# A change to a kernel

A Trainium2 kernel in raw Bass. Each change is traced through the code before it is run; then its result is given, and at the end why.

## The inputs

From the reference program:

~~~python
kernel_name = 'mk_recurrent_d1_jaxref_r8_1667d9'
~~~

The reference program's inputs, by name, type and shape:

~~~text
L0_attn_hidden_states: float32 [2, 1024, 256]
L0_attn_in_proj_w: float32 [1344, 256]
L0_attn_conv_w: float32 [768, 4]
L0_attn_conv_b: float32 [768]
L0_attn_dt_bias: float32 [64]
L0_attn_A_log: float32 [64]
L0_attn_D: float32 [64]
L0_attn_norm_w: float32 [512]
L0_attn_out_proj_w: float32 [256, 512]
L0_ffn_router_w: float32 [256, 8]
L0_ffn_gate_w: float32 [8, 256, 512]
L0_ffn_up_w: float32 [8, 256, 512]
L0_ffn_down_w: float32 [8, 512, 256]
~~~

## The kernel

This version passes the check below. Parts that the changes do not touch are left out, as marked.

~~~python
from contextlib import ExitStack
import concourse.bass as bass
import numpy as np
from concourse import mybir
FP32 = mybir.dt.float32
I32 = mybir.dt.int32
U32 = mybir.dt.uint32
ALU = mybir.AluOpType
ACT = mybir.ActivationFunctionType
AX = mybir.AxisListType
P = 128
BATCH, SEQ, DM = 2, 1024, 256
DIN, HEADS, HD, NST, KC = 512, 64, 8, 128, 4
EXPERTS, DFF = 8, 512
EPS = 1e-5
TOK = BATCH * SEQ
TILES = TOK // P
TB = SEQ // P
GT = 4
GROUPS = TILES // GT
GW = GT * P
QB = TB // GT
DK = DM // P
# ... lines 24 to 32 stand in the diff
RW = HEADS + EXPERTS
XW = DM + 2
OW = DM + 1
# ... lines 36 to 61 stand in the diff
        lambda u: np.log1p(u) / u, LOG1P_DEGREE, domain=[0, 1])
    lead = cheb.convert(kind=np.polynomial.Polynomial, domain=[0, 1], window=[0, 1]).coef[-1]
    roots = [r for r in cheb.roots() if r.imag > 0]
    assert len(roots) == FACTORS and lead > 0
    return [(s ** 0.5, -s ** 0.5 * r.real, s * r.imag ** 2)
            for r, s in zip(roots, [lead] + [1.0] * (FACTORS - 1))]
# ... lines 68 to 75 stand in the diff
    for u in range(TB):
        t = first + u
        conv = []
        if u < GT or not last:
            blocks = ORDER[cut[u % GT]:cut[u % GT + 1]]
            conv = [("conv", t // GT + 1, i) for i in blocks] + [("flush", t // GT + 1, blocks[-1])]
        ahead = u + 1 < TB or not last
# ... lines 83 to 89 stand in the diff
        steps += [("tail", t - 1, 0)] * (u > 0)
# ... lines 91 to 97 stand in the diff
    out, place, a, d = [], {}, 3 * GROUPS, 0
    for kind, t, i in steps:
        place[kind, t, i] = (a, d)
        out.append((kind, t, i, a, d))
        a, d = a + CHUNKS[kind][0], d + CHUNKS[kind][1]
    return out, place, a, d
def mixer_moe_kernel(nc, x_in, w_main, w_dr, conv_c, head_v, norm_c, w_out, w_gate, w_up, w_down,
                     consts, out):
    STEPS, AT, A_END, D_END = schedule()
    FIRST = STEPS.index(("pair", 0, 0, *AT["pair", 0, 0]))
    A_P1 = 3 * GROUPS
# ... lines 109 to 114 stand in the diff
    o_tiles = o_dram[0:TOK, :].rearrange("(t p) d -> p t d", p=P)
    with ExitStack() as ctx:
        def sb(name, cols, dt=FP32):
            return ctx.enter_context(nc.sbuf_tensor(name, [P, cols], dt))
        def sem(name):
            return ctx.enter_context(nc.semaphore(name))
        CONST = sb("CONST", N_CONST * P)[:, :].rearrange("p (m t) -> p m t", m=N_CONST)
        W_MAIN = sb("W_MAIN", DK * 2 * (DIN + P))[:, :].rearrange("p (k n) -> p k n", k=DK)
        W_DR = sb("W_DR", DK * RW)[:, :].rearrange("p (k n) -> p k n", k=DK)
        CONVC = sb("CONVC", XB * 5)[:, :].rearrange("p (b j) -> p b j", j=5)
# ... lines 125 to 128 left out
        DT = sb("DT", TILES * HEADS)
# ... lines 130 to 134 left out
        EA = sb("EA", HEADS)
        ZERO = sb("ZERO", XW)[:, :]
        ARENA_COLS = 41740
        ARENA = sb("ARENA", ARENA_COLS)
# ... lines 139 to 142 left out
        def part(cols):
            at = place[0]
            place[0] += cols
            assert place[0] <= ARENA_COLS, place[0]
            return ARENA[:, at:at + cols]
# ... lines 148 to 150 left out
        CTERM = part(XB * (KC - 1)).rearrange("p (b j) -> p b j", b=XB)
        XBC, GATE = [], []
        for _ in range(2):
            XBC.append(part(XB * GW).rearrange("p (b t) -> p b t", b=XB))
            GATE.append(part(HB * GW).rearrange("p (b t) -> p b t", b=HB))
# ... lines 156 to 182 stand in the diff
        SPQ = part(FACTORS * GT * HEADS).rearrange("p (f c) -> p f c", f=FACTORS)
        SPB = part(FACTORS)
        place[0] = conv_end
        X = part(TILES * XW).rearrange("p (t d) -> p t d", d=XW)
        XN = X
# ... lines 188 to 208 left out
        FX = [part(XW) for _ in range(FXN)]
# ... lines 210 to 225 left out
        def sems(names):
            return [sem(n) for n in names.split()]
        a_written, a_moved, d_written, d_moved = sems("a_written a_moved d_written d_moved")
        dve_chain, sp_chain, spq_made, spb_made = sems("dve_chain sp_chain spq_made spb_made")
        x_loaded = [sem(f"x_loaded{g}") for g in range(GROUPS)]
        ident_in, consts_in, w_loaded, iota_made, zero_made, slots_zeroed = sems(
            "ident_in consts_in w_loaded iota_made zero_made slots_zeroed")
        var_ready, rstd_ready, xn_ready, xn_kept = sems("var_ready rstd_ready xn_ready xn_kept")
        abs_ready, u_ready, ea_ready, da_ready, sig_ready, hot_ready = sems(
            "abs_ready u_ready ea_ready da_ready sig_ready hot_ready")
        v_ready, routed, scattered, w_out_scaled, taps_halved = sems(
# ... lines 237 to 245 stand in the diff
        fx_loaded = [sem(f"fx_loaded{i}") for i in range(FXN)]
        fxt_full, fxt_ready, fg_full, fu_full, ft_ready, fa_ready, fh_ready, fht_full, fht_ready, fy_full = sems(
            "fxt_full fxt_ready fg_full fu_full ft_ready fa_ready fh_ready fht_full fht_ready fy_full")
        tz_ready, fy_ready, token_kept, prod_made, z_made = sems("tz_ready fy_ready token_kept prod_made z_made")
        rows_made, rn_var, rn_ready, z_stored = sems("rows_made rn_var rn_ready z_stored")
        zg_loaded = [sem(f"zg_loaded{i}") for i in range(FXN)]
        z_scattered = sems("z_scattered0 z_scattered1")
        block = ctx.enter_context(nc.Block())
# ... lines 254 to 267 stand in the diff
            return BD[n % RING_D]
        def a_of(kind, t, j=0):
            return AT[kind, t, 0][0] + j + 1
        def d_of(kind, t, j=0):
            return AT[kind, t, 0][1] + j + 1
        def conv_of(q, i):
            return AT["conv", q, i][1] + 1
# ... lines 275 to 281 left out
        def cols_of(t):
            return slice((t % GT) * P, (t % GT + 1) * P)
        def heads_of(ap, t, n=1):
            return ap[:, t * HEADS:(t + n) * HEADS]
        def load_expert(e):
            signal = expert_loaded[e]
            nc.sync.dma_start(WEXP[:, e, 0:DK * DFF].rearrange("p (k n) -> p k n", k=DK),
                            w_gate[e].rearrange("(k p) n -> p k n", p=P)).then_inc(signal, 16)
            nc.sync.dma_start(WEXP[:, e, DK * DFF:2 * DK * DFF].rearrange("p (k n) -> p k n", k=DK),
                            w_up[e].rearrange("(k p) n -> p k n", p=P)).then_inc(signal, 16)
            nc.sync.dma_start(WEXP[:, e, 2 * DK * DFF:].rearrange("p (k n) -> p k n", k=KF),
                            w_down[e].rearrange("(k p) n -> p k n", p=P)).then_inc(signal, 16)
        @block.sync
        def _(sp):
# ... lines 296 to 303 left out
            sp.dma_start(HEADV[:, :], head_v[0:1, :].to_broadcast([P, 3 * HEADS])).then_inc(consts_in, 16)
            for r in range(2):
                sp.dma_start(DPART[r * HEADS:(r + 1) * HEADS, :],
                             head_v[:, V_D:V_D + HEADS].rearrange("o h -> h o")).then_inc(consts_in, 16)
            sp.dma_start(CONVC, conv_c.rearrange("p (b j) -> p b j", j=KC + 1)).then_inc(consts_in, 16)
            sp.dma_start(NORMC[:, :], norm_c).then_inc(consts_in, 16)
            sp.dma_start(W_OUT, w_out.rearrange("(b p) n -> p b n", p=P)).then_inc(consts_in, 16)
            sp.dma_start(W_MAIN, w_main.rearrange("(k p) n -> p k n", p=P)).then_inc(w_loaded, 16)
            sp.wait_ge(zero_made, 1)
            for par, unused in enumerate((ZERO, ZERO1)):
                n = (NT + 1 - par) // 2
                sp.dma_start(xs_tiles[:, par::2, :], unused.unsqueeze(1).to_broadcast([P, n, XW])).then_inc(slots_zeroed, 16)
# ... lines 316 to 331 stand in the diff
            for e in range(EARLY):
                count_expert(e)
            for par in range(2):
                sp.wait_ge(o_stored[par], 16 * (TILES // 2))
            for e in range(EARLY, EXPERTS):
# ... lines 337 to 339 left out
            def load_x(k, slot):
                sp.wait_ge(fh_ready, k - (FXN - 1))
                sp.dma_start(FX[slot].unsqueeze(1), xs_tiles[:, bass.ds(k, 1), :]).then_inc(fx_loaded[slot], 16)
# ... lines 343 to 349 left out
            rows = TOK // GROUPS
# ... lines 351 to 354 left out
        def _(pool):
# ... lines 356 to 371 left out
            for g in range(GROUPS):
                pool.wait_ge(var_ready, g + 1)
                nc.gpsimd.tensor_tensor(out=RS[:, g * GT:(g + 1) * GT], in0=VE[:, g * GT:(g + 1) * GT],
                                        in1=MHALF[:, 0:GT], op=ALU.pow).then_inc(rstd_ready, 1)
            pool.wait_ge(routed, 1)
            pool.wait_ge(slots_zeroed, 32)
            pool.wait_ge(xn_kept, GROUPS)
            for t in range(TILES):
                pool.indirect_dma_start(
                    out=xs_dram, out_offset=bass.IndirectOffsetOnAxis(ap=POS[:, t:t + 1], axis=0),
                    in_=XN[:, t, :], in_offset=None).then_inc(scattered, 16)
# ... lines 383 to 412 stand in the diff
                        out=Y[par], in0=XBC[q % 2][:, 0:HB, cols_of(t)],
                        in1=ETS[par].unsqueeze(1).to_broadcast([P, HB, P]), op=ALU.mult).then_inc(y0_ready, 1)
                    if t > 0:
                        pool.wait_ge(d_moved, d_of("mid", t - 1, NEW))
                    if u == 0:
                        zero = ZERO[:, 0:DM].unsqueeze(1).to_broadcast([P, DIN // DM, DM])
                        nc.gpsimd.tensor_tensor(out=S1.rearrange("p (r d) -> p r d", d=DM), in0=zero, in1=zero,
                                                op=ALU.add).then_inc(s1_ready, 1)
# ... lines 421 to 456 left out
        def _(act):
            for g in range(GROUPS):
                par = g % 2
                for h in range(2):
# ... lines 461 to 463 left out
                    for c in range(2):
                        at = g * GW + (2 * h + c) * P
# ... lines 466 to 478 left out
            nc.scalar.activation(SIG.rearrange("p (t e) -> p t e", e=EXPERTS),
                                 DTR.rearrange("p (t c) -> p t c", c=RW)[:, :, HEADS:], ACT.Exp,
                                 scale=-1.0).then_inc(sig_ready, 1)
            def conv_tanh(q, i):
                blk, bank = i - HB, bank_of_d(AT["conv", q, i][1])
                act.wait_ge(taps_done, nth_acc(q, i))
                nc.scalar.activation(bank[:, :], XBC[q % 2][:, blk, :], ACT.Tanh).then_inc(tanh_done, 1)
            def softplus_squares(g):
                if g > 0:
                    act.wait_ge(sp_chain, (g - 1) * SP_OPS + FACTORS)
                for f in range(FACTORS):
                    ins = nc.scalar.activation(SPQ[:, f, :], heads_of(DA, g * GT, GT), ACT.Square,
                                               scale=FACTOR[f][0], bias=SPB[:, f:f + 1])
                ins.then_inc(spq_made, 1)
            def act_step(kind, t, i, a, d):
                par = t % 2
                if kind == "conv":
                    q, blk, bank = t, i - HB, bank_of_d(d)
# ... lines 497 to 501 left out
                    act.wait_ge(d_written, d + 1)
                    if i < HB:
                        nc.scalar.activation(GATE[q % 2][:, i, :], bank[:, :], ACT.Tanh, scale=0.5).then_inc(tanh_done, 1)
                    else:
                        ins = nc.scalar.activation(XBC[q % 2][:, blk, :], bank[:, :], ACT.Identity,
                                                   scale=CONVC[:, blk, KC - 1:KC], bias=CONVC[:, blk, KC:KC + 1])
                        if q % QB == 0:
                            ins = nc.scalar.activation(HIST[:, blk, :], bank[:, GW - (KC - 1):GW], ACT.Copy)
                        ins.then_inc(acc_made, 1)
                        if prev is not None:
                            conv_tanh(q, prev)
                if kind == "flush" and i >= HB:
# ... lines 514 to 552 stand in the diff
                if kind == "norm":
                    act.wait_ge(hg_ready, t + 1)
                    if t > 1:
                        act.wait_ge(a_moved, a_of("tail", t - 2))
                    nc.scalar.activation(SQ[par], HG[par], ACT.Square).then_inc(sq_made, 1)
                if kind == "tail":
                    act.wait_ge(a_written, a + 1)
                    if t > 1:
                        act.wait_ge(o_stored[par], 16 * (t // 2))
                    nc.scalar.activation(O[par], bank_of_a(a)[:, 0:OW], ACT.Copy).then_inc(a_moved, 1)
# ... lines 563 to 612 left out
        def _(pe):
# ... lines 614 to 631 left out
            def bank_a(n):
                pe.wait_ge(a_moved, n - RING_A + 1)
                return bank_of_a(n)
            def bank_d(n):
                if n >= RING_D:
                    pe.wait_ge(d_moved, n - RING_D + 1)
                return bank_of_d(n)
            def pe_step(kind, t, i, a, d):
                par, q, u = t % 2, t // GT, t % TB
                if kind == "rank":
# ... lines 642 to 644 left out
                    nc.tensor.matmul(bank[:, TE:2 * TE], lhsT=CONST[:, C_ONE, :], rhs=HOT, start=True,
                                     stop=True).then_inc(a_written, 1)
                if kind == "conv":
                    bank = bank_d(d)
                    for k in range(DK):
                        ins = nc.tensor.matmul(
                            bank[:, :], lhsT=W_MAIN[:, k, i * P:(i + 1) * P],
                            rhs=XNT[:, k, t * GW:(t + 1) * GW], start=(k == 0), stop=(k == DK - 1))
# ... lines 653 to 671 stand in the diff
                        ins = nc.tensor.transpose(bank[:, blk * P:(blk + 1) * P], XBC[q % 2][:, blk, cols_of(t)], ident())
# ... lines 673 to 698 stand in the diff
                        pe.wait_ge(s1_ready, t + 1)
                    else:
                        pe.wait_ge(d_moved, d_of("mid", t - 1, NEW))
                    for blk in range(HB):
                        ins = nc.tensor.matmul(bank[:, blk * P:(blk + 1) * P], lhsT=state[:, blk * P:(blk + 1) * P],
                                               rhs=XBC[q % 2][:, HB + 1, cols_of(t)], start=True, stop=True)
# ... lines 705 to 712 stand in the diff
                    if t == 0:
                        pe.wait_ge(w_out_scaled, 1)
                    pe.wait_ge(hg_ready, t + 1)
                    for blk in range(HB):
                        nc.tensor.matmul(bank[:, 0:DM], lhsT=HG[par][:, blk, :], rhs=W_OUT[:, blk, :],
                                         start=(blk == 0), stop=(blk == HB - 1))
                    pe.wait_ge(sq_made, t + 1)
# ... lines 720 to 722 left out
                    ins.then_inc(a_written, 1)
# ... lines 724 to 731 left out
            def turn(k, par, slot, loads):
# ... lines 733 to 766 left out
            with pe.Fori(0, (NT - 3) // FXN) as i:
                for j in range(FXN):
                    k, par, slot = i * FXN + (2 + j), j % 2, (3 + j) % FXN
# ... lines 770 to 781 left out
        def _(dve):
# ... lines 783 to 787 left out
            def tt(out, a, b, op):
                return nc.vector.tensor_tensor(out=out, in0=a, in1=b, op=op)
# ... lines 790 to 839 left out
            rank = AT["rank", 0, 0][0]
# ... lines 841 to 874 left out
            def softplus(g, k):
                dt, u = heads_of(DT, g * GT, GT), heads_of(DA, g * GT, GT)
                if k == 0:
                    dve.wait_ge(spq_made, g + 1)
                else:
                    dve.wait_ge(sp_chain, g * SP_OPS + k)
                if k < FACTORS:
                    ins = nc.vector.scalar_tensor_tensor(out=SPP, in0=SPQ[:, k, :], scalar=FACTOR[k][2],
                                                         in1=u if k == 0 else SPP, op0=ALU.add, op1=ALU.mult)
                else:
# ... lines 885 to 894 stand in the diff
                if n < SP_OPS:
                    softplus(0, n)
                elif n < SP_OPS + 2:
                    rates(n - SP_OPS)
# ... lines 899 to 909 left out
            def taps(q, i, d):
                blk, bank = i - HB, bank_of_d(d)
# ... lines 912 to 927 left out
            def conv_silu(q, i):
                bank = bank_of_d(AT["conv", q, i][1])
                dve.wait_ge(tanh_done, nth_tanh(q, i))
                if i < HB:
                    half, other, to = GATE[q % 2][:, i, :], bank[:, :], GATE[q % 2][:, i, :]
                else:
                    half, other, to = bank[:, :], XBC[q % 2][:, i - HB, :], XBC[q % 2][:, i - HB, :]
                nc.vector.scalar_tensor_tensor(out=to, in0=half, scalar=1.0, in1=other,
                                               op0=ALU.add, op1=ALU.mult).then_inc(d_moved, 1)
            def dve_step(kind, t, i, a, d):
# ... lines 938 to 947 left out
                if kind == "flush":
                    conv_silu(t, i)
                if kind == "head":
                    dve.wait_ge(d_written, d + 1)
# ... lines 952 to 1022 stand in the diff
                    tt(S, bank_of_d(d + NEW)[:, :], S1, ALU.add).then_inc(d_moved, 1)
                    dve.wait_ge(d_moved, d + NEW)
                    dve.wait_ge(d_moved, conv_of(q, HB - 1))
                    if t > 1:
                        dve.wait_ge(a_moved, a_of("tail", t - 2))
                        dve.wait_ge(sq_made, t - 1)
                    tt(HG[par], Y[par], GATE[q % 2][:, :, cols_of(t)], ALU.mult).then_inc(hg_ready, 1)
# ... lines 1030 to 1047 left out
            def expert_output(k, par):
                slot = k % FXN
# ... lines 1050 to 1067 left out
def kernel(**inputs):
# ... lines 1069 to 1076 left out
    conv = np.concatenate([get("L0_attn_conv_w"), get("L0_attn_conv_b")[:, None]], axis=1)
    conv = np.concatenate([by_p(conv[:DIN]), conv[DIN:]])
# ... lines 1079 to 1098 left out
~~~

## The check

Each version is built for the chip and then run in the instruction-level simulator with its race detector on. The run must end, and the outputs must be finite and agree with the reference within bounds. A version can fail by a data race, a semaphore race, a deadlock, NaN or inf, wrong values, a read of memory that it has not written, or a refusal by the build. The simulator fills memory that was never written with NaN and refuses most reads of bytes that still belong to an earlier tile.

## Change 1, to the kernel above

~~~diff
--- before.py
+++ after.py
@@ -24,9 +24,10 @@
 HB = DIN // P
 XB = HB + 2
 LEVELS = 7
-SUF, NEXT = LEVELS - 1, LEVELS
-SLOTS = NEXT + 1
+PAIRS = LEVELS // 2
+TOP, SUF = PAIRS, PAIRS + 1
 XSLOTS = SUF + 1
+RW_X = DIN + HEADS
 KF = DFF // P
 NT = TILES + EXPERTS - 1
 WE = DK * DFF * 2 + KF * DM
@@ -36,26 +37,30 @@
 ZW = OW + DM
 FXN = 4
 RING_A, RING_D = 3, 5
-C_ID, C_SUM, C_ONE, C_TRI, C_SHIFT = 0, 1, SLOTS + 1, SLOTS + 2, SLOTS + 3
-C_MASK = C_SHIFT + 1
-C_REACH = C_MASK + LEVELS - 1
-N_CONST = C_REACH + 4
+C_ID, C_SUM, C_ONE, C_TRI = 0, 1, XSLOTS + 1, XSLOTS + 2
+C_MASK = C_TRI + 1
+C_REACH = C_MASK + PAIRS + 1
+N_CONST = C_REACH + 5
 V_BIAS, V_ALOG, V_D = 0, HEADS, 2 * HEADS
 LOG1P_DEGREE = 8
 FACTORS = LOG1P_DEGREE // 2
+def times(lev, bit):
+    return [t for t in range(P) if (t >> lev) & 1 == bit]
 def constant_matrices():
     k, t = np.arange(P)[:, None], np.arange(P)[None, :]
-    mats = [k == t]
-    reach = []
-    for lev in range(1, LEVELS):
-        same = (k >> lev) == (t >> lev)
-        mats.append(same & np.where((t >> lev) & 1, k <= t, k > t))
-        reach.append((same & (k <= t))[:, (np.arange(P) >> lev) & 1 == 1])
-    mats += [k > t, k == t + 1, k >= 0 * t, k < t, t == k + 1]
-    for lev in range(1, LEVELS):
-        mats.append(((k >> lev) & 1 == 0) & ((t >> lev) & 1 == 1) & ((k >> lev + 1) == (t >> lev + 1)))
-    reach = np.concatenate([*reach, k <= t], axis=1)
-    mats += np.split(reach, 4, axis=1)
+    within, masks, reach = [], [], []
+    for j in range(PAIRS):
+        lev = np.repeat([2 * j, 2 * j + 1], P // 2)
+        source, target = (np.array(times(2 * j, bit) + times(2 * j + 1, bit)) for bit in (0, 1))
+        within.append((k >> lev == source >> lev) & (k > source))
+        masks.append((lev[:, None] == lev) & (source[:, None] >> lev + 1 == target >> lev + 1))
+    top = LEVELS - 1
+    within += [(k >> top == t >> top) & (k > t), k > t]
+    masks.append((k >> top == 0) & (t >> top == 1))
+    for lev in [*range(1, LEVELS), LEVELS, 0, 0]:
+        of = np.arange(P) if lev == LEVELS else np.array(times(lev, 1))
+        reach.append((k >> lev == of >> lev) & (k <= of))
+    mats = [k == t, *within, k >= 0 * t, k < t, *masks, *np.split(np.concatenate(reach, axis=1), 5, axis=1)]
     return np.stack([m.astype(np.float32) for m in mats], axis=1)
 def log1p_factors():
     cheb = np.polynomial.chebyshev.Chebyshev.interpolate(
@@ -68,8 +73,9 @@
 BLOCKS = HB + XB
 CUT = [0, 2, 5, 8]
 CHUNKS = {"rank": (1, 0), "conv": (0, 1), "flush": (0, 0), "pair": (3, 0), "head": (1, 1), "norm": (0, 0),
-          "mid": (0, 5), "turn": (2, 0), "tail": (1, 0)}
+          "sort": (0, 0), "mid": (0, PAIRS + 3), "turn": (1, 0), "tail": (1, 0)}
 ORDER = [*range(HB, BLOCKS), *range(HB)]
+SORT_AT = 2
 def steps_of(first, last):
     cut = CUT + [BLOCKS]
     steps = []
@@ -83,7 +89,10 @@
         if ahead:
             steps += [("pair", t + 1, 0)] * (u % 2) + [("head", t + 1, 0)]
         early = u + 1 < TB
-        steps += conv[:-1] * early + [("norm", t - 1, 0)] * (u > 0) + conv[-1:] * early + [("mid", t, 0)]
+        steps += conv[:-1] * early + [("norm", t - 1, 0)] * (u > 0) + conv[-1:] * early
+        if u % GT == SORT_AT and conv:
+            steps.append(("sort", t // GT + 1, 0))
+        steps.append(("mid", t, 0))
         if ahead:
             steps.append(("turn", t + 1, 0))
         steps += conv * (not early)
@@ -91,7 +100,8 @@
     return steps + [("norm", first + TB - 1, 0), ("tail", first + TB - 1, 0)]
 def schedule():
     first = [("conv", 0, i) for i in ORDER]
-    steps = first[:3] + [("rank", 0, 0)] + first[3:] + [("flush", 0, ORDER[-1]), ("pair", 0, 0), ("head", 0, 0),
+    steps = first[:3] + [("rank", 0, 0)] + first[3:8] + [("sort", 0, 0)] + first[8:] + [
+        ("flush", 0, ORDER[-1]), ("pair", 0, 0), ("head", 0, 0),
                                                         ("turn", 0, 0)]
     for b in range(BATCH):
         steps += steps_of(b * TB, b == BATCH - 1)
@@ -109,6 +119,7 @@
     FACTOR = [tuple(float(v) for v in f) for f in log1p_factors()]
     x_dram = x_in.rearrange("(t p) d -> p t d", p=P)
     xs_dram = nc.dram_tensor("x_by_expert", [NT * P, XW], FP32).ap()
+    xr_dram = nc.dram_tensor("source_rows", [TILES, P, RW_X], FP32).ap()
     z_dram = nc.dram_tensor("final_rows", [TOK + 2, DM], FP32).ap()
     o_dram = nc.dram_tensor("mixer_rows", [TOK + 2, ZW], FP32).ap()
     xs_tiles = xs_dram.rearrange("(t p) d -> p t d", p=P)
@@ -156,27 +167,24 @@
             if len(GATE) == 1:
                 part(max(0, FXN * XW + EARLY * WE - place[0]))
         conv_end = place[0]
-        XS = [part(XSLOTS * DIN).rearrange("p (l c) -> p l c", l=XSLOTS) for _ in range(2)]
-        E = part(SLOTS * P).rearrange("p (l c h) -> p l c h", l=SLOTS, c=2)
+        XS = [part(XSLOTS * RW_X).rearrange("p (l c) -> p l c", l=XSLOTS) for _ in range(2)]
+        E = part(XSLOTS * P).rearrange("p (l c h) -> p l c h", l=XSLOTS, c=2)
         ETOT = [part(P).rearrange("p (c h) -> p c h", c=2) for _ in range(2)]
         E2 = [part(XSLOTS * HEADS).rearrange("p (l h) -> p l h", l=XSLOTS) for _ in range(2)]
-        GM = [part((LEVELS - 1) * P).rearrange("p (l t) -> p l t", l=LEVELS - 1) for _ in range(2)]
-        GD = [part(2) for _ in range(2)]
-        GJUNK = part(2 * P)
+        GM = [part((PAIRS + 1) * P).rearrange("p (l t) -> p l t", l=PAIRS + 1) for _ in range(2)]
+        GD = [part(1) for _ in range(2)]
+        GJUNK = part(P)
+        BC = part(2 * PAIRS * GW).rearrange("p (w j c n) -> p w j c n", w=2, j=PAIRS, c=GT)
         W0 = [part(P) for _ in range(2)]
-        W1 = [part(P) for _ in range(2)]
-        ET = [part(DIN) for _ in range(2)]
-        ETN = [part(P) for _ in range(2)]
+        ET = [part((LEVELS + 2) * 64) for _ in range(4)]
         ETS = [part(P) for _ in range(2)]
-        DAR = [part(4 * HEADS).rearrange("p (c r h) -> p c r h", c=2, r=2) for _ in range(2)]
+        DAR = [part(2 * HEADS) for _ in range(2)]
         Y = [part(DIN).rearrange("p (b t) -> p b t", b=HB) for _ in range(2)]
-        PR = part(DIN // 2)
         HG = [part(DIN).rearrange("p (b t) -> p b t", b=HB) for _ in range(2)]
         SQ = [part(DIN).rearrange("p (b t) -> p b t", b=HB) for _ in range(2)]
         S = part(DIN)
         S1 = part(DIN)
         BT = [part(P) for _ in range(2)]
-        XT = [part(DIN) for _ in range(2)]
         O = [part(OW) for _ in range(2)]
         ZERO1 = part(XW)
         SPP = part(GT * HEADS)
@@ -237,9 +245,11 @@
             "v_ready routed scattered w_out_scaled taps_halved")
         acc_made, taps_done, tanh_done, carry_chain, conv_chain = sems(
             "acc_made taps_done tanh_done carry_chain conv_chain")
-        e2_ready, x_scaled, s1_ready, y0_ready = sems("e2_ready x_scaled s1_ready y0_ready")
-        gd_ready, w0_ready, w1_ready, hg_ready, sq_made, p_chain, y_chain = sems(
-            "gd_ready w0_ready w1_ready hg_ready sq_made p_chain y_chain")
+        e2_ready, x_scaled, s1_ready, y0_ready, bc_sorted, rows_out = sems(
+            "e2_ready x_scaled s1_ready y0_ready bc_sorted rows_out")
+        rows_in = sems("rows_in0 rows_in1")
+        gd_ready, w0_ready, hg_ready, sq_made, p_chain, y_chain = sems(
+            "gd_ready w0_ready hg_ready sq_made p_chain y_chain")
         o_stored = sems("o_stored0 o_stored1")
         expert_loaded = [sem(f"expert_loaded{e}") for e in range(EXPERTS)]
         experts_in = sem("experts_in")
@@ -254,14 +264,11 @@
         SP_OPS = FACTORS + 1
         def ident():
             return CONST[:, C_ID, :]
-        def odd(ap, lev):
+        def bit(ap, lev, value):
             m = 1 << lev
-            if len(ap.shape) == 2:
-                return ap.rearrange("p (q o m) -> p q o m", o=2, m=m)[:, :, 1, :]
-            return ap.rearrange("p b (q o m) -> p b q o m", o=2, m=m)[:, :, :, 1, :]
+            return ap.rearrange("p b (q o m) -> p b q o m", o=2, m=m)[:, :, :, value, :]
         BX, BG, BU, BH = ([BANKS[i], BANKS[4 + i]] for i in range(4))
-        Z_CHUNKS = (LEVELS - 1) // 2
-        OFF, NEW = Z_CHUNKS, Z_CHUNKS + 1
+        OFF, NEW = PAIRS + 1, PAIRS + 2
         def bank_of_a(n):
             return BA[n % RING_A]
         def bank_of_d(n):
@@ -316,16 +323,33 @@
             sp.dma_start(o_dram[0:TOK, OW:ZW], x_in).then_inc(rows_made, 16)
             sp.dma_start(o_dram[TOK:TOK + 2, 0:OW], ZERO[0:2, 0:OW]).then_inc(rows_made, 16)
             sp.dma_start(o_dram[TOK:TOK + 2, OW:ZW], ZERO[0:2, 0:DM]).then_inc(rows_made, 16)
-            for t in range(TILES):
-                sp.wait_ge(a_moved, a_of("tail", t))
-                sp.dma_start(o_tiles[:, t:t + 1, 0:OW], O[t % 2].unsqueeze(1)).then_inc(o_stored[t % 2], 16)
-                if t == TB + GT:
-                    sp.wait_ge(hg_ready, TB + GT)
-                    sp.wait_ge(scattered, 16 * TILES)
-                    for k in range(FXN):
-                        sp.dma_start(FX[k].unsqueeze(1), xs_tiles[:, k:k + 1, :]).then_inc(fx_loaded[k], 16)
+            def sort_rows(t):
+                par = t % 2
+                sp.wait_ge(a_moved, a_of("head", t))
+                sp.dma_start(xr_dram[t], XS[par][:, SUF, :]).then_inc(rows_out, 16)
+                sp.wait_ge(rows_out, 16 * (t + 1))
+                for j in range(PAIRS):
+                    if t > 1:
+                        sp.wait_ge(d_moved, d_of("mid", t - 2, 1 + j))
+                    for half in range(2):
+                        rows = xr_dram[t].rearrange("(q o m) c -> q o m c", o=2, m=1 << 2 * j + half)[:, 0, :, :]
+                        sp.dma_start(XS[par][half * 64:half * 64 + 64, j, :], rows).then_inc(rows_in[par], 16)
+            def sp_step(kind, t, i, a, d):
+                if kind == "head":
+                    sort_rows(t)
+                    if t == TB + GT + 1:
+                        sp.wait_ge(hg_ready, TB + GT)
+                        sp.wait_ge(scattered, 16 * TILES)
+                        for k in range(FXN):
+                            sp.dma_start(FX[k].unsqueeze(1), xs_tiles[:, k:k + 1, :]).then_inc(fx_loaded[k], 16)
                     for e in range(EARLY):
-                        load_expert(e)
+                        if min(TB + GT + 1 + e, TILES - 1) == t:
+                            load_expert(e)
+                if kind == "tail":
+                    sp.wait_ge(a_moved, a_of("tail", t))
+                    sp.dma_start(o_tiles[:, t:t + 1, 0:OW], O[t % 2].unsqueeze(1)).then_inc(o_stored[t % 2], 16)
+            for s in STEPS[FIRST:]:
+                sp_step(*s)
             def count_expert(e):
                 sp.wait_ge(expert_loaded[e], 3 * 16)
                 sp.sem_inc(experts_in, 1)
@@ -383,30 +407,40 @@
             pool.wait_ge(scattered, 16 * TILES)
             pool.wait_ge(da_ready, 1)
             def sources(t):
-                par = t % 2
+                par, first = t % 2, t - t % 2
                 if t > 1:
                     pool.wait_ge(x_scaled, (t - 1) * XSLOTS)
-                pool.wait_ge(a_moved, a_of("pair", t - par, 1))
+                def scaled(rows, out_slot, in_slot):
+                    nc.gpsimd.tensor_tensor(
+                        out=XS[par][rows, out_slot, 0:DIN].rearrange("p (a h) -> p a h", a=HD),
+                        in0=E2[par][rows, out_slot, :].unsqueeze(1).to_broadcast([rows.stop, HD, HEADS]),
+                        in1=XS[par][rows, in_slot, 0:DIN].rearrange("p (a h) -> p a h", a=HD),
+                        op=ALU.mult).then_inc(x_scaled, 1)
+                pool.wait_ge(a_moved, a_of("pair", first, 1))
                 nc.gpsimd.tensor_tensor(
-                    out=E2[par], in0=E[:, 0:XSLOTS, par, :],
-                    in1=heads_of(DT, t).unsqueeze(1).to_broadcast([P, XSLOTS, HEADS]), op=ALU.mult).then_inc(e2_ready, 1)
-                pool.wait_ge(e2_ready, t + 1)
+                    out=E2[par][:, TOP:, :], in0=E[:, TOP:, par, :],
+                    in1=heads_of(DT, t).unsqueeze(1).to_broadcast([P, 2, HEADS]), op=ALU.mult).then_inc(e2_ready, 1)
+                pool.wait_ge(e2_ready, 2 * t + 1)
                 pool.wait_ge(a_moved, a_of("head", t))
-                for slot in range(XSLOTS):
-                    if t > 1:
-                        chunk = slot // 2 if slot < SUF else NEW
-                        pool.wait_ge(d_moved, d_of("mid", t - 2, chunk))
-                    nc.gpsimd.tensor_tensor(
-                        out=XS[par][:, slot, :].rearrange("p (a h) -> p a h", a=HD),
-                        in0=E2[par][:, slot, :].unsqueeze(1).to_broadcast([P, HD, HEADS]),
-                        in1=XT[par].rearrange("p (a h) -> p a h", a=HD), op=ALU.mult).then_inc(x_scaled, 1)
+                if t > 1:
+                    pool.wait_ge(d_moved, d_of("mid", t - 2))
+                scaled(slice(0, 64), TOP, SUF)
+                pool.wait_ge(rows_in[par], 16 * 2 * PAIRS * (t // 2 + 1))
+                nc.gpsimd.tensor_tensor(
+                    out=E2[par][:, 0:PAIRS, :], in0=E[:, 0:PAIRS, par, :], in1=XS[par][:, 0:PAIRS, DIN:],
+                    op=ALU.mult).then_inc(e2_ready, 1)
+                pool.wait_ge(e2_ready, 2 * t + 2)
+                for j in range(PAIRS):
+                    scaled(slice(0, P), j, j)
+                pool.wait_ge(x_scaled, t * XSLOTS + 1)
+                scaled(slice(0, P), SUF, SUF)
             def pool_step(kind, t, i, a, d):
                 par = t % 2
                 if kind == "head" and t == 0:
                     sources(0)
                 if kind == "mid":
                     q, u = t // GT, t % TB
-                    pool.wait_ge(a_moved, a_of("turn", t, 1))
+                    pool.wait_ge(a_moved, a_of("turn", t))
                     if t > 1:
                         pool.wait_ge(hg_ready, t - 1)
                     nc.gpsimd.tensor_tensor(
@@ -514,39 +548,58 @@
                     conv_tanh(t, i)
                 if kind == "pair":
                     if t > 0:
-                        act.wait_ge(e2_ready, t)
-                        act.wait_ge(w1_ready, t)
-                    for j in range(2):
-                        act.wait_ge(a_written, a + j + 1)
-                        nc.scalar.activation(E[:, 4 * j:4 * j + 4, :, :],
-                                             bank_of_a(a + j)[:, :].rearrange("p (l c h) -> p l c h", c=2, h=HEADS),
-                                             ACT.Exp).then_inc(a_moved, 1)
-                    act.wait_ge(a_written, a + 3)
+                        act.wait_ge(e2_ready, 2 * t)
+                    act.wait_ge(a_written, a + 1)
+                    nc.scalar.activation(E[:, 0:4, :, :],
+                                         bank_of_a(a)[:, :].rearrange("p (l c h) -> p l c h", c=2, h=HEADS),
+                                         ACT.Exp).then_inc(a_moved, 1)
+                    act.wait_ge(a_written, a + 2)
+                    bank = bank_of_a(a + 1)
                     if t > 3:
                         act.wait_ge(s1_ready, t - 2)
-                    nc.scalar.activation(ETOT[t // 2 % 2], bank_of_a(a + 2)[:, 0:P].rearrange("p (c h) -> p c h", c=2),
-                                         ACT.Exp).then_inc(a_moved, 1)
+                        act.wait_ge(hg_ready, t - 2)
+                    nc.scalar.activation(E[:, SUF, :, :], bank[:, 0:P].rearrange("p (c h) -> p c h", c=2), ACT.Exp)
+                    nc.scalar.activation(ETOT[t // 2 % 2], bank[:, P:2 * P].rearrange("p (c h) -> p c h", c=2), ACT.Exp)
+                    def spread(columns, source):
+                        for c in range(2):
+                            for r in range(2):
+                                ins = nc.scalar.activation(ET[(t + c) % 4][r * HEADS:(r + 1) * HEADS, columns],
+                                                           source[c * HEADS:(c + 1) * HEADS, :], ACT.Exp)
+                        ins.then_inc(a_moved, 1)
+                    spread(slice(0, 64), bank[:, 2 * P:2 * P + 64])
+                    act.wait_ge(a_written, a + 3)
+                    spread(slice(64, 64 + DIN), bank_of_a(a + 2)[:, :])
+                if kind == "sort":
+                    q = t
+                    act.wait_ge(d_moved, conv_of(q, HB + 1 + HB))
+                    if q > 0:
+                        act.wait_ge(d_written, d_of("head", q * GT - 1))
+                    for w in range(2):
+                        for lev in range(2 * PAIRS):
+                            at = lev % 2 * 64
+                            ins = nc.scalar.activation(
+                                BC[:, w, lev // 2, :, at:at + 64].rearrange("p c (q m) -> p c q m", m=1 << lev),
+                                bit(XBC[q % 2][:, HB + w, :].rearrange("p (c n) -> p c n", c=GT), lev, w), ACT.Copy)
+                    ins.then_inc(bc_sorted, 1)
                 if kind == "head":
                     if t > 1:
-                        act.wait_ge(x_scaled, (t - 1) * XSLOTS)
+                        act.wait_ge(d_moved, d_of("mid", t - 2, NEW))
+                    if t == 0:
+                        act.wait_ge(scattered, 16 * TILES)
+                    nc.scalar.activation(XS[par][:, SUF, DIN:], heads_of(DT, t), ACT.Copy)
                     act.wait_ge(a_written, a + 1)
-                    nc.scalar.activation(XT[par], bank_of_a(a)[:, :], ACT.Copy).then_inc(a_moved, 1)
-                    act.wait_ge(gd_ready, 2 * t + 2)
+                    nc.scalar.activation(XS[par][:, SUF, 0:DIN], bank_of_a(a)[:, :], ACT.Copy).then_inc(a_moved, 1)
+                    act.wait_ge(gd_ready, t + 1)
                     if t > 1:
-                        act.wait_ge(a_moved, a_of("turn", t - 2, 1))
+                        act.wait_ge(a_moved, a_of("turn", t - 2))
                     nc.scalar.activation(W0[par].rearrange("p (r h) -> p r h", r=2),
                                          heads_of(DT, t).unsqueeze(1).to_broadcast([P, 2, HEADS]), ACT.Copy,
-                                         scale=GD[par][:, 0:1]).then_inc(w0_ready, 1)
+                                         scale=GD[par]).then_inc(w0_ready, 1)
                 if kind == "turn":
-                    if t > 1:
-                        act.wait_ge(hg_ready, t - 1)
                     act.wait_ge(a_written, a + 1)
-                    nc.scalar.activation(ET[par], bank_of_a(a)[:, :], ACT.Exp).then_inc(a_moved, 1)
-                    act.wait_ge(a_written, a + 2)
-                    bank = bank_of_a(a + 1)
+                    bank = bank_of_a(a)
                     nc.scalar.activation(BT[par], bank[:, 0:P], ACT.Copy)
-                    nc.scalar.activation(ETN[par], bank[:, P:2 * P], ACT.Copy)
-                    nc.scalar.activation(ETS[par], bank[:, 2 * P:3 * P], ACT.Identity,
+                    nc.scalar.activation(ETS[par], bank[:, P:2 * P], ACT.Identity,
                                          bias=DPART[:, 0:1]).then_inc(a_moved, 1)
                     if t % GT == 0 and t + GT < TILES:
                         softplus_squares(t // GT + 1)
@@ -653,19 +706,27 @@
                     ins.then_inc(d_written, 1)
                 if kind == "pair":
                     pe.wait_ge(da_ready, t // 2 + 1)
-                    da = DAR[t // 2 % 2][:, :, 0, :]
-                    for j in range(2):
-                        bank = bank_a(a + j)
-                        for slot in range(4 * j, 4 * j + 4):
-                            ins = nc.tensor.matmul(bank[:, (slot % 4) * P:(slot % 4 + 1) * P],
-                                                   lhsT=CONST[:, C_SUM + slot, :], rhs=da, start=True, stop=True)
-                        ins.then_inc(a_written, 1)
-                    nc.tensor.matmul(bank_a(a + 2)[:, 0:P], lhsT=CONST[:, C_ONE, :], rhs=da, start=True,
-                                     stop=True).then_inc(a_written, 1)
+                    da = DAR[t // 2 % 2]
+                    def sums(bank, at, stationary, moving, cols):
+                        return nc.tensor.matmul(bank[:, at:at + cols], lhsT=stationary, rhs=moving, start=True, stop=True)
+                    bank = bank_a(a)
+                    for slot in range(4):
+                        ins = sums(bank, slot * P, CONST[:, C_SUM + slot, :], da, P)
+                    ins.then_inc(a_written, 1)
+                    bank = bank_a(a + 1)
+                    sums(bank, 0, CONST[:, C_SUM + SUF, :], da, P)
+                    sums(bank, P, CONST[:, C_ONE, :], da, P)
+                    sums(bank, 2 * P, da, CONST[:, C_REACH + 4, 0:64], 64).then_inc(a_written, 1)
+                    sums(bank_a(a + 2), 0, da, CONST[:, C_REACH:C_REACH + 4, :].rearrange("p m t -> p (m t)"),
+                         4 * P).then_inc(a_written, 1)
                 if kind == "head":
                     pe.wait_ge(d_moved, conv_of(q, BLOCKS - 1))
+                    pe.wait_ge(bc_sorted, q + 1)
                     bank = bank_d(d)
-                    nc.tensor.matmul(bank[:, 0:P], lhsT=XBC[q % 2][:, HB, cols_of(t)],
+                    for j in range(PAIRS):
+                        nc.tensor.matmul(bank[:, j * P:(j + 1) * P], lhsT=BC[:, 0, j, t % GT, :],
+                                         rhs=BC[:, 1, j, t % GT, :], start=True, stop=True)
+                    nc.tensor.matmul(bank[:, PAIRS * P:], lhsT=XBC[q % 2][:, HB, cols_of(t)],
                                      rhs=XBC[q % 2][:, HB + 1, cols_of(t)], start=True, stop=True).then_inc(d_written, 1)
                     bank = bank_a(a)
                     for blk in range(HB):
@@ -673,26 +734,26 @@
                     ins.then_inc(a_written, 1)
                 if kind == "turn":
                     bank = bank_a(a)
-                    nc.tensor.matmul(bank[:, :], lhsT=DAR[t // 2 % 2][:, par, :, :].rearrange("p r h -> p (r h)"),
-                                     rhs=CONST[:, C_REACH:C_REACH + 4, :].rearrange("p m t -> p (m t)"),
-                                     start=True, stop=True).then_inc(a_written, 1)
-                    bank = bank_a(a + 1)
                     nc.tensor.transpose(bank[:, 0:P], XBC[q % 2][:, HB, cols_of(t)], ident())
-                    pe.wait_ge(w1_ready, t + 1)
-                    nc.tensor.transpose(bank[:, P:2 * P], W1[par], ident())
                     pe.wait_ge(w0_ready, t + 1)
-                    nc.tensor.transpose(bank[:, 2 * P:3 * P], W0[par], ident()).then_inc(a_written, 1)
+                    nc.tensor.transpose(bank[:, P:2 * P], W0[par], ident()).then_inc(a_written, 1)
                 if kind == "mid":
-                    for lev in range(1, LEVELS):
-                        if lev % 2 == 1:
-                            bank = bank_d(d + lev // 2)
-                        pe.wait_ge(x_scaled, t * XSLOTS + lev)
+                    pe.wait_ge(d_moved, d_of("head", t))
+                    bank = bank_d(d)
+                    pe.wait_ge(x_scaled, t * XSLOTS + 1)
+                    for blk in range(HB):
+                        ins = nc.tensor.matmul(bank[:, blk * 64:(blk + 1) * 64],
+                                               lhsT=XS[par][0:64, TOP, blk * P:(blk + 1) * P],
+                                               rhs=GM[par][0:64, TOP, 64:], start=True, stop=True)
+                    ins.then_inc(d_written, 1)
+                    for j in range(PAIRS):
+                        bank = bank_d(d + 1 + j)
+                        pe.wait_ge(x_scaled, t * XSLOTS + 2 + j)
                         for blk in range(HB):
-                            at = ((lev - 1) % 2) * HB * 64 + blk * 64
-                            ins = nc.tensor.matmul(bank[:, at:at + 64], lhsT=XS[par][:, lev - 1, blk * P:(blk + 1) * P],
-                                                   rhs=odd(GM[par][:, lev - 1, :], lev), start=True, stop=True)
-                        if lev % 2 == 0:
-                            ins.then_inc(d_written, 1)
+                            ins = nc.tensor.matmul(bank[:, blk * P:(blk + 1) * P],
+                                                   lhsT=XS[par][:, j, blk * P:(blk + 1) * P],
+                                                   rhs=GM[par][:, j, :], start=True, stop=True)
+                        ins.then_inc(d_written, 1)
                     bank = bank_d(d + OFF)
                     state = S1 if u == 0 else S
                     if u == 0:
@@ -705,8 +766,8 @@
                     ins.then_inc(d_written, 1)
                     bank = bank_d(d + NEW)
                     pe.wait_ge(x_scaled, (t + 1) * XSLOTS)
-                    pe.wait_ge(a_moved, a_of("turn", t, 1))
-                    nc.tensor.matmul(bank[:, :], lhsT=BT[par], rhs=XS[par][:, SUF, :], start=True,
+                    pe.wait_ge(a_moved, a_of("turn", t))
+                    nc.tensor.matmul(bank[:, :], lhsT=BT[par], rhs=XS[par][:, SUF, 0:DIN], start=True,
                                      stop=True).then_inc(d_written, 1)
                 if kind == "tail":
                     bank = bank_a(a)
@@ -885,10 +946,9 @@
                     ins = nc.vector.scalar_tensor_tensor(out=dt, in0=dt, scalar=0.0, in1=SPP, op0=ALU.max, op1=ALU.add)
                 ins.then_inc(sp_chain, 1)
             def rates(n):
-                twice = [P, 2, 2, HEADS]
                 dve.wait_ge(sp_chain, (n // 2 + 1) * SP_OPS)
-                tt(DAR[n % 2], heads_of(DT, 2 * n, 2).rearrange("p (c h) -> p c h", c=2).unsqueeze(2).to_broadcast(twice),
-                   EA[:, :].unsqueeze(1).unsqueeze(1).to_broadcast(twice), ALU.mult).then_inc(da_ready, 1)
+                tt(DAR[n % 2].rearrange("p (c h) -> p c h", c=2), heads_of(DT, 2 * n, 2).rearrange("p (c h) -> p c h", c=2),
+                   EA[:, :].unsqueeze(1).to_broadcast([P, 2, HEADS]), ALU.mult).then_inc(da_ready, 1)
             def first_softplus(n):
                 if n == 0:
                     dve.wait_ge(ea_ready, 2)
@@ -952,71 +1012,65 @@
                     bank = bank_of_d(d)
                     if t > 1:
                         dve.wait_ge(w0_ready, t - 1)
-                    for j, m in enumerate((C_ID, C_SHIFT)):
-                        nc.vector.tensor_tensor_reduce(
-                            out=GJUNK[:, j * P:(j + 1) * P], in0=bank[:, 0:P], in1=CONST[:, m, :], scale=1.0, scalar=0.0,
-                            op0=ALU.mult, op1=ALU.add, accum_out=GD[par][:, j:j + 1]).then_inc(gd_ready, 1)
-                    tt(GM[par], bank[:, 0:P].unsqueeze(1).to_broadcast([P, LEVELS - 1, P]),
-                       CONST[:, C_MASK:C_MASK + LEVELS - 1, :], ALU.mult).then_inc(d_moved, 1)
-                    dve.wait_ge(gd_ready, (t + 1) * 2)
-                    dve.wait_ge(a_moved, a_of("pair", t - par, 1))
-                    nc.vector.scalar_tensor_tensor(
-                        out=W1[par].rearrange("p (r h) -> p r h", r=2),
-                        in0=E[:, NEXT, par, :].unsqueeze(1).to_broadcast([P, 2, HEADS]), scalar=GD[par][:, 1:2],
-                        in1=heads_of(DT, t).unsqueeze(1).to_broadcast([P, 2, HEADS]),
-                        op0=ALU.mult, op1=ALU.mult).then_inc(w1_ready, 1)
+                    nc.vector.tensor_tensor_reduce(
+                        out=GJUNK, in0=bank[:, PAIRS * P:], in1=ident(), scale=1.0, scalar=0.0,
+                        op0=ALU.mult, op1=ALU.add, accum_out=GD[par]).then_inc(gd_ready, 1)
+                    tt(GM[par], bank[:, :].rearrange("p (l t) -> p l t", l=PAIRS + 1),
+                       CONST[:, C_MASK:C_MASK + PAIRS + 1, :], ALU.mult).then_inc(d_moved, 1)
                 if kind == "mid":
-                    dve.wait_ge(a_moved, a_of("turn", t, 1))
-                    def z_of(lev):
-                        at = ((lev - 1) % 2) * HB * 64
-                        return bank_of_d(d + (lev - 1) // 2)[:, at:at + HB * 64].rearrange("p (b n) -> p b n", b=HB)
-                    def scale(lev):
-                        if lev == 0:
-                            pairs = XBC[q % 2][:, 0:HB, cols_of(t)].rearrange("p b (q o) -> p b q o", o=2)[:, :, :, 0]
-                            decay = ETN[par].rearrange("p (q o) -> p q o", o=2)[:, :, 0]
-                            tt(PR.rearrange("p (b q) -> p b q", b=HB), pairs,
-                               decay.unsqueeze(1).to_broadcast([P, HB, 64]), ALU.mult).then_inc(p_chain, 1)
-                            return
-                        if lev % 2 == 1:
-                            dve.wait_ge(d_written, d + lev // 2 + 1)
-                        z = z_of(lev)
-                        tt(z, z, ET[par][:, (lev - 1) * 64:lev * 64].unsqueeze(1).to_broadcast([P, HB, 64]),
+                    dve.wait_ge(a_moved, a_of("turn", t))
+                    def z_of(c):
+                        n = P if c else 64
+                        return bank_of_d(d + c)[:, 0:HB * n].rearrange("p (b n) -> p b n", b=HB)
+                    def scale(c):
+                        dve.wait_ge(d_written, d + c + 1)
+                        z, at = z_of(c), (c - 1) * P if c else (LEVELS - 1) * 64
+                        n = z.shape[2]
+                        tt(z, z, ET[t % 4][:, at:at + n].unsqueeze(1).to_broadcast([P, HB, n]),
                            ALU.mult).then_inc(p_chain, 1)
                     def add(lev):
-                        dve.wait_ge(p_chain, t * P_TILE + lev + 1)
-                        if lev == 0:
+                        c = 0 if lev == LEVELS - 1 else 1 + lev // 2
+                        dve.wait_ge(p_chain, t * P_TILE + c + 1)
+                        if c == 0:
                             dve.wait_ge(y0_ready, t + 1)
-                        elif lev % 2 == 1:
-                            dve.wait_ge(y_chain, t * Y_TILE + lev // 2 + 1)
-                        if lev > 2 and lev % 2 == 1:
-                            dve.wait_ge(d_moved, d + lev // 2)
-                        m = 1 << lev
-                        y = odd(Y[par], lev)
-                        of = PR.rearrange("p (b n) -> p b n", b=HB) if lev == 0 else z_of(lev)
-                        ins = tt(y, y, of.rearrange("p b (q m) -> p b q m", m=m), ALU.add)
-                        if lev % 2 == 0 and lev > 0:
-                            ins.then_inc(d_moved, 1)
-                            dve.wait_ge(d_moved, d + lev // 2)
+                        elif lev % 2 == 0:
+                            dve.wait_ge(d_moved, d + c)
                         else:
-                            ins.then_inc(y_chain, 1)
-                            dve.wait_ge(y_chain, t * Y_TILE + (lev + 1) // 2 + 1)
-                    P_TILE, Y_TILE = LEVELS + 1, (LEVELS + 1) // 2
-                    scale(0)
-                    for lev in range(1, LEVELS):
-                        scale(lev)
-                        add(lev - 1)
+                            dve.wait_ge(y_chain, t * PAIRS + c)
+                        at = lev % 2 * 64 if c else 0
+                        y = bit(Y[par], lev, 1)
+                        ins = tt(y, y, z_of(c)[:, :, at:at + 64].rearrange("p b (q m) -> p b q m", m=1 << lev), ALU.add)
+                        ins.then_inc(d_moved if c == 0 or lev % 2 else y_chain, 1)
+                    def extra(k):
                         later = t // GT + 1
                         if later < GROUPS:
-                            if t % GT == 0 and lev <= SP_OPS:
-                                softplus(later, lev - 1)
-                            if t % 2 == 1 and lev == LEVELS - 1:
+                            if t % GT == 0:
+                                softplus(later, k)
+                            if t % 2 == 1 and k == SP_OPS - 1:
                                 rates(2 * later + t % GT // 2)
+                    P_TILE = PAIRS + 2
+                    scale(0)
+                    scale(1)
+                    add(LEVELS - 1)
+                    extra(0)
+                    add(0)
+                    scale(2)
+                    add(1)
+                    extra(1)
+                    add(2)
+                    scale(3)
+                    add(3)
+                    extra(2)
+                    add(4)
+                    extra(3)
                     dve.wait_ge(d_written, d + OFF + 1)
                     z = bank_of_d(d + OFF)[:, :].rearrange("p (b t) -> p b t", b=HB)
-                    tt(z, z, ET[par][:, (LEVELS - 1) * 64:].unsqueeze(1).to_broadcast([P, HB, P]),
+                    tt(z, z, ET[t % 4][:, LEVELS * 64:].unsqueeze(1).to_broadcast([P, HB, P]),
                        ALU.mult).then_inc(p_chain, 1)
-                    add(LEVELS - 1)
+                    add(LEVELS - 2)
+                    extra(4)
                     dve.wait_ge(p_chain, (t + 1) * P_TILE)
+                    dve.wait_ge(d_moved, d + OFF)
                     tt(Y[par], Y[par], z, ALU.add).then_inc(d_moved, 1)
                     dve.wait_ge(d_written, d + NEW + 1)
                     dve.wait_ge(s1_ready, t + 1)
~~~

### Trace

1. Inventory.
- Constants: PAIRS=3, TOP=3, SUF=4, XSLOTS=5, RW_X=576; new matrices and offsets.
- Schedule: `turn` shrinks to one A chunk, `mid` grows to six D chunks, and a `sort` step is added.
- DRAM: `source_rows` is added.
- Arena: XS, E, E2, GM, GD, GJUNK, ET and DAR are resized, BC is new, and W1, ETN, PR and XT go.
- Semaphores: bc_sorted, rows_out and rows_in0/1 are new; w1_ready goes.
- SP: it walks STEPS, writing rows out and gathering them back.
- Pool: five scalings, partly in place.
- ACT: pair exponentials into ET, `sort`, and head copies into XS.
- PE: paired matmuls.
- DVE: masks, scale/add order, softplus extras.

2. Matrices. The list has 1 identity + 5 within + 1 + 1 + 4 masks + 5 reach = 17. C_ONE=6, C_TRI=7, C_MASK=8, C_REACH=12, N_CONST=17 agree. Reach columns are six levels of 64 (384), 128 for LEVELS, and two copies of level 0, which make 640 = 5·128. ET gets level 0 in columns 0:64 and the rest from 64, so level l sits at 64·l and the full reach at 448. `scale(0)` uses 384 (level 6), c=1..3 use 0, 128, 256, and OFF uses 448. All match. For level 0, `k > source` within one time is empty, giving factor 1 at the source, and the target factor is exp(da_t), which is right.

3. Sorted order. The DMA takes `o` index 0 with m = 1 << (2j+half) into partitions half·64 onward, the order of `times(lev, 0)`. BC uses bit w: 0 for B and 1 for C. The G block is therefore [source, target], as the masks are. `add` reads column offset lev%2·64 into `bit(Y, lev, 1)`, shape [p,4,q,m] on both sides. Top uses rows 0:64 and target columns 64:, and fills 4·64 columns of the bank. The math holds.

4. Space. The changed buffers, with W0, took 7168+1024+896+1536+4+256+256+256+1024+256+512+256+1024 = 14468 columns. They now take 5760+640+640+1024+2+128+3072+256+2304+256 = 14082. The space taken in the arena shrinks by 386 columns, and CONST shrinks too.

5. Aliasing under X. X spans 4128 columns from `conv_end`, so XS[0] and the start of XS[1] overlap it. The first XS write is ACT's head(0), behind `act.wait_ge(scattered, 16 * TILES)`; the row DMAs wait on `a_of("head", t)`. E begins at 5760 and BC at 8450, past X. Temporaries in lines 188 to 208 are left out, so their overlap with E and BC cannot be judged.

6. Sort step. sort(0) follows eight convs (4..9, 0, 1) and waits for conv_of(0, 9), which DVE moves after ACT's tanh for block 9, itself issued on ACT at conv(0). No cycle. For q=1, u=2 has blocks 9, 0, 1 and their flush before sort. The wait `d_of("head", 3)` refers to head(3), earlier in the same turn, so BC is free. head(4) waits bc_sorted 2. At the last batch u=6 has an empty `conv` and no sort; q=0..3 each sort once.

7. XS life. For t=2, ACT rewrites SUF after `d_of("mid", 0, NEW)`; that implies PE's NEW matmul and all Pool scalings of tile 0. Could Pool scale SUF in place while the row store still reads it? Pool first waits rows_in at 96·(t//2+1). Those gathers were issued only after `sp.wait_ge(rows_out, 16 * (t + 1))`, the full completion count the Trainium skill's DMA page asks for. That page also says two DMAs on a queue are unordered, and this wait orders the DRAM read after the write. TOP's read of SUF is closed by `pool.wait_ge(x_scaled, t * XSLOTS + 1)`.

8. Semaphore sharing. Six DMAs share rows_in[par]. Those of t+2 start after mid(t) chunk 1 moved, which requires x_scaled 5t+2, which follows Pool's wait for t. So 96 cannot be filled by later transfers. Slot j is overwritten after mid(t-2) chunk 1+j moved. For t=0,1 there is no mid(t-2) that reads the slot.

9. E, E2, ET. Pair(2) waits e2_ready 4, both increments of tiles 0 and 1. Sources waits `a_of("pair", first, 1)`, whose increment comes after E's SUF exponential. ET[(t+c)%4] at pair(4) overwrites tiles 0 and 1; hg_ready 2 covers mid(1). DVE reads ET after turn(t), later on ACT than the pair. ACT's DT read in head is ordered by pair's a_written, through da_ready and sp_chain. The input and output start partitions of `spread` are 0 or 64, whole quadrants; the operands are SBUF and PSUM, legal for ScalarE.

10. Removed hg_ready wait in turn. ETS[par] was read by Pool at t-2 and BT[par] by PE. ACT head(t) has waited d_moved NEW of t-2, which DVE reaches after y0_ready t-1 and the NEW matmul. Closed there.

11. DVE counts. p_chain: scales 0..3 plus OFF = 5 = P_TILE. d_moved: add(6), add(1), add(3), add(5), OFF, NEW = 6 in chunk order. y_chain: add(0), add(2), add(4) = 3 per tile; add(1) waits 3t+1, add(3) 3t+2, add(5) 3t+3. add(0) waits d+1, add(2) d+2, add(4) d+3, and the final add d+4. Each Y update follows the prior one. `extra` runs softplus 0..4, equal to SP_OPS; rates(2) at mid(1) rewrites DAR[0], whose only reader now is pair(0).

12. Rings. In mid PE needs d_moved d+1 for chunk 5, that is chunk 0 moved, which DVE does without chunk 5. Pair's three A chunks get three increments: one direct and one per `spread`. Each bank is released only after its last read. PE waits head(t)'s d_moved before reading GM.

13. SP order. head(t+1) precedes tail(t-1), while ACT tail(t) needs only store t-2. At t=13 the hg_ready 12 wait is mid(11), one step earlier. No cycle. `min(TB + GT + 1 + e, TILES - 1)` is at most 15, so every early expert is loaded once.

14. Operands. The gather has a [64,576] destination and a [q,m,576] source: equal elements, different rank. Whether the builder takes that is not shown by any printed line; the Trainium skill does not say. The destination's partitions are dim 0 alone, and rows are contiguous. The [64, …] matmul starts both operands at partition 0. The sort copies have three free dims at most.

15. Weighing. No ordering fault or wrong index appeared. The riskiest access is the in-place scaling of SUF beside the row store, closed by the rows_in wait resting on rows_out. The residual risks are the rank mismatch in the gather and hidden arena overlaps. The forecast is a pass.

Verdict before the run: it passes the check (chance of passing: 77 in 100).

### Result

The version passed the check. It also gave the right result on a Trainium2 chip.

## Why change 1 passed

A near version failed with a data race:

~~~text
RaceCondition: Single-core race (core 0)
WRITE(ARENA) without proper synchronization with prior op READ(ARENA) that updates scattered to 176, but this WRITE only waited on scattered >= 0. The prior op is SDMA packets on SWDGE queue 0 (qPoolDynamic) engines 0,1,2,3,4,5,6,7,8,9,10,11,12,13,14,15 (#10 on engine 0).
Prior Instruction I-456 :  PL DMACopy out=[dt.float32@x_by_expert_set:[[258, 2944], [1, 258]]] in=[dt.float32@ARENA_set+21020:[[41740, 128], [1, 258]], dt.uint32@POS_set+10:[[16, 128], [1, 1]], R[Pool_last_index_454]] queue=qPoolDynamic mode=Copy oob_is_err=True cce_op=AluOpType.bypass single_packet=False ant_dge_precooked=False  update:S[scattered]+=16
[cut]
~~~

From that version to this one:

~~~diff
--- before.py
+++ after.py
@@ -585,4 +585,6 @@
                     if t > 1:
                         act.wait_ge(d_moved, d_of("mid", t - 2, NEW))
+                    if t == 0:
+                        act.wait_ge(scattered, 16 * TILES)
                     nc.scalar.activation(XS[par][:, SUF, DIN:], heads_of(DT, t), ACT.Copy)
                     act.wait_ge(a_written, a + 1)
~~~

X and XS share ARENA from `place[0] = conv_end`, so XS[0] lies over token rows that Pool's indirect DMAs still read. The base kernel's ACT head copy wrote XT. The first XS writes came from Pool, behind `pool.wait_ge(scattered, 16 * TILES)`. The change makes ACT the first writer, through `XS[par][:, SUF, DIN:]`, and a wait on Pool's queue does not hold ACT. The line that does is `act.wait_ge(scattered, 16 * TILES)` at t == 0.

The near version lacks exactly that wait. Its message names a read at 21020 that brings `scattered` to 176 = 16·11, so the tile is 10. Tile 10 starts 10·258 = 2580 columns in, which puts X and XS[0] at 18440. SUF's DT columns are then 21256 to 21319, and tile 10 ends at 21277: 22 columns overlap. The message prints no writer instruction; the DT copy is the likely one, since it comes before even the `a_written` wait and overlaps these bytes.

The later writers follow from the same wait: the row DMAs wait on `a_of("head", t)`, which ACT signals after it. The deciding rule comes from the message and the DMA skill page: a DMA's full completion count, not a part of it, shows that it is done with its bytes.

The trace in hindsight. The forecast was right. Step 5 decided it: it found XS[0] and the start of XS[1] under X and quoted the `scattered` wait on ACT. Step 15 nevertheless ranked the in-place SUF scaling as the riskiest access, while the near version broke at step 5's place. Recounted and agreeing: 17 matrices, 14468 against 14082 columns, BC at 8450, 96 per gather set, 5 p_chain and 6 d_moved per tile. The result settles step 14's doubt: the builder accepts the [64,576] gather from a [q,m,576] source. It also answers, for this check, step 5's doubt about temporaries in left-out lines, which the step rested open.

To carry over. When a change moves the first write of an aliased buffer to another engine, check that this engine itself waits for the full completion count of every DMA still reading the old contents, or waits on a signal that another engine gives after such a wait, because the former writer's wait alone does not cover it.
